# A change to a kernel

A Trainium2 kernel in raw Bass. Each change is traced through the code before it is run; then its result is given, and at the end why.

## The inputs

From the reference program:

~~~python
kernel_name = 'mk_cond_seq_d1_seqx_r2_b93546'
_drawn_inputs = setup_inputs
def setup_inputs(seed: int=0):
    np.random.seed(seed)
    _w = jnp.asarray
    def _rec_inputs():
        import jax
        import jax.numpy as jnp
        _rk = jax.random.key(seed)
        x = -1.528e-05 + 0.9999 * jax.random.normal(jax.random.fold_in(_rk, 1), (8, 512, 1024), jnp.float32)
        _lenS = 512 - jax.random.randint(jax.random.fold_in(_rk, 7), (8,), 0, max(1, 512 // 4) + 1, jnp.int32)
        _lenS2 = 512 - jax.random.randint(jax.random.fold_in(_rk, 8), (8,), 0, max(1, 512 // 4) + 1, jnp.int32)
        itok_B_1_2 = jax.random.randint(jax.random.fold_in(_rk, 11), (8,), 1, 3, jnp.int32)
        return (x, itok_B_1_2)
    x, itok_B_1_2 = _rec_inputs()
    def _L0_cond_setup():
        import jax, jax.numpy as jnp
        import numpy as np
        H = 1024
        K = 512
        R = 3
        B = 8
        S = 1024
        LN_EPS = 1e-05
        key = jax.random.key(seed)
        ks = jax.random.split(key, 8)
        sd_d = 1.0 / np.sqrt(H)
        sd_u = 1.0 / np.sqrt(K)
        return {'role': jax.random.randint(ks[0], (B,), 0, R), 'hidden_states': jax.random.normal(ks[1], (B, S, H), dtype=jnp.float32), 'W_down': jax.random.uniform(ks[2], (R, H, K), jnp.float32, -sd_d, sd_d), 'b_down': jax.random.uniform(ks[3], (R, K), jnp.float32, -sd_d, sd_d), 'W_up': jax.random.uniform(ks[4], (R, K, H), jnp.float32, -sd_u, sd_u), 'b_up': jax.random.uniform(ks[5], (R, H), jnp.float32, -sd_u, sd_u), 'gamma': jnp.ones((R, H), jnp.float32), 'beta': jnp.zeros((R, H), jnp.float32)}
    _L0_cond_all = _L0_cond_setup()
    _L0_cond_in = {k: v for k, v in _L0_cond_all.items() if k in ('W_down', 'b_down', 'W_up', 'b_up', 'gamma', 'beta')}
    del _L0_cond_all
    return {'x': x, 'itok_B_1_2': itok_B_1_2, 'L0_cond_W_down': _L0_cond_in['W_down'], 'L0_cond_b_down': _L0_cond_in['b_down'], 'L0_cond_W_up': _L0_cond_in['W_up'], 'L0_cond_b_up': _L0_cond_in['b_up'], 'L0_cond_gamma': _L0_cond_in['gamma'], 'L0_cond_beta': _L0_cond_in['beta']}
def setup_inputs(seed=0):
    import zlib
    import numpy as np
    out = dict(_drawn_inputs(seed))
    spreads = {'L0_cond_gamma': (1.0, 0.2), 'L0_cond_beta': (0.0, 0.1)}
    factors = {'L0_cond_b_down': 8.0}
    for name, (base, spread) in spreads.items():
        noise = np.random.default_rng([zlib.crc32(name.encode()), seed]).standard_normal(out[name].shape)
        drawn = base * np.exp(spread * noise) if base else spread * noise
        out[name] = jnp.asarray(drawn.astype(out[name].dtype))
    for name, factor in factors.items():
        out[name] = (out[name] * factor).astype(out[name].dtype)
    return out
~~~

## The kernel

This version passes the check below. Lines that stand in the diff are not repeated here, as marked.

~~~python
from contextlib import ExitStack
import concourse.bass as bass
from concourse import mybir
P = 128
LN_EPS = 1e-05
ALU = mybir.AluOpType
ACT = mybir.ActivationFunctionType
F32 = mybir.dt.float32
BF16 = mybir.dt.bfloat16
F32R = mybir.dt.float32r
I32 = mybir.dt.int32
def bass_role_adapter_layernorm(
    nc: bass.Bass,
    x: bass.AP,
    xT: bass.AP,
    roles: bass.AP,
    W_down: bass.AP,
    b_down_cols: bass.AP,
    W_up: bass.AP,
    b_up: bass.AP,
    gamma: bass.AP,
    beta: bass.AP,
    out: bass.AP,
):
    B, S, H = x.shape
    R, _, K = W_down.shape
    HC = H // P
    KC = K // P
    NT = S // P
    NLOAD = 4
# ... lines 31 to 46 stand in the diff
        wd_hi = sb("wd_hi", [P, NLOAD, CPL * K], F32R)
        wd_lo = sb("wd_lo", [P, NLOAD, CPL * K], F32R)
        wu_hi = sb("wu_hi", [P, KC, H], F32R)
        wu_lo = sb("wu_lo", [P, KC, H], F32R)
        h_full = sb("h_full", [P, KC, S], F32)
# ... lines 52 to 60 stand in the diff
        neg_mean = sb("neg_mean", [P, NT], F32)
        neg_mean_scaled = sb("neg_mean_scaled", [P, NT], F32)
# ... lines 63 to 70 stand in the diff
        minus_half = sb("minus_half", [P, 1], F32)
        down_ps = ctx.enter_context(nc.psum_tensor("down_ps", [P, KC, BANK], F32))
# ... lines 73 to 89 stand in the diff
        x_split = sem("x_split")
        wd_split = sem("wd_split")
        wu_split = sem("wu_split")
        h_split = sem("h_split")
        d_part_used = sem("d_part_used")
        down_ready = sem("down_ready")
        up_ready = sem("up_ready")
        last_half_ready = sem("last_half_ready")
        biased = sem("biased")
        summed = sem("summed")
        last_half_summed = sem("last_half_summed")
        half_means_ready = sem("half_means_ready")
# ... lines 102 to 121 stand in the diff
        def is_last(batch):
            return isinstance(batch, int) and batch == B - 1
# ... lines 124 to 194 stand in the diff
            steps(0)
# ... lines 196 to 201 stand in the diff
            sp.wait_ge(last_stored, 16 * HALVES)
        @block.tensor
        def _(pe):
            PASSES = ((wd_hi, x_hi), (wd_hi, x_lo), (wd_lo, x_hi))
            def down(n, c, kc, down_pass, start=False, stop=False):
                wd_part, x_part = PASSES[down_pass]
                return pe.matmul(down_ps[:, kc, :], wd_part[:, n, c * K + kc * P:c * K + (kc + 1) * P],
                                 x_part[:, n, c * S:(c + 1) * S], start=start, stop=stop)
            def up(t, kc, halves=range(HALVES)):
                for h_part, wu_part in ((h_hi, wu_hi), (h_hi, wu_lo), (h_lo, wu_hi)):
                    for i in halves:
                        half = slice(i * BANK, (i + 1) * BANK)
                        mm = pe.matmul(up_ps[:, t % 2, half], h_part[:, kc, t * P:(t + 1) * P], wu_part[:, kc, half],
                                       start=(kc == 0 and h_part is h_hi and wu_part is wu_hi),
                                       stop=(kc == KC - 1 and h_part is h_lo))
                return mm
            def steps(b):
                first = is_first(b)
                if not first:
# ... lines 221 to 234 stand in the diff
                for kc in range(KC):
                    for n in range(NLOAD // 2, NLOAD):
                        if kc == 0:
                            pe.wait_ge(x_split, NLOAD * b + n + 1)
                            pe.wait_ge(wd_split, NLOAD * b + n + 1)
                        for c in range(CPL):
                            for down_pass in range(len(PASSES)):
                                mm = down(n, c, kc, down_pass,
                                          stop=(n == NLOAD - 1 and c == CPL - 1 and down_pass == len(PASSES) - 1))
                    mm.then_inc(down_ready, 1)
# ... lines 245 to 251 stand in the diff
                        for i in range(HALVES):
                            for kc in range(KC):
                                mm = up(t, kc, [i])
                            mm.then_inc(last_half_ready, 1)
                        continue
                    for kc in range(KC):
                        if t == 0:
                            pe.wait_ge(wu_split, KC * b + kc + 1)
                            pe.wait_ge(h_split, KC * b + kc + 1)
                        mm = up(t, kc)
                    mm.then_inc(up_ready, 1)
            pe.wait_ge(zeros_ready, 1)
            for _ in range(WARM_UP):
                pe.matmul(up_ps[:, 0, 0:BANK], squares[:, 0:P], squares[:, 0:BANK], start=True, stop=True)
            steps(0)
            with pe.Fori(1, B - 1) as b:
                steps(b)
            steps(B - 1)
# ... lines 270 to 280 stand in the diff
                else:
# ... lines 282 to 299 stand in the diff
                act.mul(half_means[:, 0:1], half_sums[:, 0:1], -1.0 / H * H ** -0.5).then_inc(half_means_ready, 1)
                act.mul(half_means[:, 1:2], half_sums[:, 0:1], -1.0 / H).then_inc(half_means_ready, 1)
                act.wait_ge(half_means_ready, 2)
                act.wait_ge(last_half_summed, 2)
                act.activation(neg_mean_scaled[:, t:t + 1], half_sums[:, 1:2], ACT.Identity, bias=half_means[:, 0:1],
                               scale=-1.0 / H * H ** -0.5).then_inc(scaled_mean_ready, 1)
# ... lines 306 to 399 stand in the diff
                dve.scalar_tensor_tensor(out=rows[:, t, :], in0=up_ps[:, t % 2, :], scalar=1.0,
                                         in1=rows[:, t, :], op0=ALU.mult, op1=ALU.add,
                                         accum_out=row_sum[:, t:t + 1]).then_inc(summed, 1)
            def sum_last_half(i):
                t, half = NT - 1, slice(i * BANK, (i + 1) * BANK)
                dve.wait_ge(biased, NT * B)
                dve.wait_ge(last_half_ready, i + 1)
# ... lines 407 to 478 stand in the diff
    from concourse.bass_utils import run_bass_kernel_spmd
    x = np.ascontiguousarray(inputs["x"])
    roles = np.ascontiguousarray(inputs["itok_B_1_2"])
    b_down = np.ascontiguousarray(inputs["L0_cond_b_down"])
    R, K = b_down.shape
    arrays = {
        "x": x,
        "xT": np.ascontiguousarray(x.transpose(0, 2, 1)),
        "roles": roles.reshape(1, -1),
        "W_down": np.ascontiguousarray(inputs["L0_cond_W_down"]),
        "b_down_cols": np.ascontiguousarray(b_down.reshape(R, K // P, P).transpose(2, 0, 1).reshape(P, -1)),
        "W_up": np.ascontiguousarray(inputs["L0_cond_W_up"]),
        "b_up": np.ascontiguousarray(inputs["L0_cond_b_up"]),
        "gamma": np.ascontiguousarray(inputs["L0_cond_gamma"]),
        "beta": np.ascontiguousarray(inputs["L0_cond_beta"]),
    }
    nc = bacc.Bacc("TRN2", target_bir_lowering=False, num_devices=1)
    args = [nc.dram_tensor(name, a.shape, mybir.dt.from_np(a.dtype), kind="ExternalInput").ap()
            for name, a in arrays.items()]
    out = nc.dram_tensor("out", x.shape, mybir.dt.from_np(x.dtype), kind="ExternalOutput").ap()
    bass_role_adapter_layernorm(nc, *args, out)
    result = run_bass_kernel_spmd(nc, [arrays], core_ids=[0])
    return result.results[0]["out"]
~~~

## The check

Each version is built for the chip and then run in the instruction-level simulator with its race detector on. The run must end, and the outputs must be finite and agree with the reference within bounds. A version can fail by a data race, a semaphore race, a deadlock, NaN or inf, wrong values, a read of memory that it has not written, or a refusal by the build. The simulator fills memory that was never written with NaN and refuses most reads of bytes that still belong to an earlier tile.

## Change 1, to the kernel above

~~~diff
--- before.py
+++ after.py
@@ -31,16 +31,15 @@
     CPL = HC // NLOAD
     BANK = 512
     HALVES = H // BANK
-    NSTAGE = 2
     WARM_UP = 12
-    assert KC == NLOAD and S == BANK and K == BANK and HALVES == 2 and NT == 4
+    assert KC == NLOAD and S == BANK and K == BANK and HALVES == 2 and NT == 4 and CPL == 2
     with ExitStack() as ctx:
         def sb(name, shape, dt):
             return ctx.enter_context(nc.sbuf_tensor(name, shape, dt))
         def sem(name):
             return ctx.enter_context(nc.semaphore(name))
-        x_stage = sb("x_stage", [P, NSTAGE, CPL * S], F32)
-        wd_stage = sb("wd_stage", [P, NSTAGE, CPL * K], F32)
+        x_stage = sb("x_stage", [P, NLOAD, CPL * S], F32)
+        wd_stage = sb("wd_stage", [P, NLOAD, CPL * K], F32)
         wu_stage = sb("wu_stage", [P, KC, H], F32)
         x_hi = sb("x_hi", [P, NLOAD, CPL * S], F32R)
         x_lo = sb("x_lo", [P, NLOAD, CPL * S], F32R)
@@ -52,9 +51,9 @@
         h_hi = sb("h_hi", [P, KC, S], F32R)
         h_lo = sb("h_lo", [P, KC, S], F32R)
         rows = sb("rows", [P, NT, H], F32)
-        b_up_all = sb("b_up_all", [P, R * H], F32)
-        gamma_all = sb("gamma_all", [P, R * H], F32)
-        beta_all = sb("beta_all", [P, R * H], F32)
+        b_up_row = sb("b_up_row", [P, H], F32)
+        gamma_row = sb("gamma_row", [P, H], F32)
+        beta_row = sb("beta_row", [P, H], F32)
         b_down_all = sb("b_down_all", [P, R * KC], F32)
         roles_sb = sb("roles_sb", [1, B], I32)
         row_sum = sb("row_sum", [P, NT], F32)
@@ -63,8 +62,9 @@
         half_sums = sb("half_sums", [P, HALVES], F32)
         half_means = sb("half_means", [P, 2], F32)
         squares = sb("squares", [P, H], BF16)
-        var = sb("var", [P, NT, HALVES], F32)
-        var_eps = sb("var_eps", [P, NT, 2], F32)
+        var = sb("var", [P, NT], F32)
+        half_var = sb("half_var", [P, HALVES], F32)
+        var_eps = sb("var_eps", [P, NT], F32)
         rstd = sb("rstd", [P, NT], F32)
         eps = sb("eps", [P, 1], F32)
         unused = sb("unused", [P, 1], F32)
@@ -73,17 +73,21 @@
         up_ps = ctx.enter_context(nc.psum_tensor("up_ps", [P, 2, H], F32))
         roles_landed = sem("roles_landed")
         b_down_landed = sem("b_down_landed")
-        params_landed = sem("params_landed")
-        x_landed = [sem(f"x_landed{i}") for i in range(NSTAGE)]
-        wd_landed = [sem(f"wd_landed{i}") for i in range(NSTAGE)]
-        first_chunk_landed = sem("first_chunk_landed")
+        b_up_landed = sem("b_up_landed")
+        gamma_landed = sem("gamma_landed")
+        beta_landed = sem("beta_landed")
+        x_landed = [sem(f"x_landed{i}") for i in range(NLOAD)]
+        wd_landed = [sem(f"wd_landed{i}") for i in range(NLOAD)]
+        first_x_landed = sem("first_x_landed")
+        first_wd_landed = sem("first_wd_landed")
         wu_landed = [sem(f"wu_landed{i}") for i in range(KC)]
         rows_landed = [sem(f"rows_landed{t}") for t in range(NT)]
         stored = [sem(f"stored{t}") for t in range(NT)]
         last_stored = sem("last_stored")
         x_hi_ready = sem("x_hi_ready")
         wd_hi_ready = sem("wd_hi_ready")
-        first_chunk_hi = sem("first_chunk_hi")
+        first_x_hi = sem("first_x_hi")
+        first_wd_hi = sem("first_wd_hi")
         wu_hi_ready = sem("wu_hi_ready")
         h_full_ready = sem("h_full_ready")
         h_hi_ready = sem("h_hi_ready")
@@ -102,20 +106,16 @@
         scaled_mean_ready = sem("scaled_mean_ready")
         mean_ready = sem("mean_ready")
         var_ready = sem("var_ready")
+        half_var_ready = sem("half_var_ready")
         half_var_eps_ready = sem("half_var_eps_ready")
-        params_spread = sem("params_spread")
         zeros_ready = sem("zeros_ready")
         constants_ready = sem("constants_ready")
         var_eps_ready = sem("var_eps_ready")
         rstd_ready = sem("rstd_ready")
         scaled = sem("scaled")
         normed = sem("normed")
-        def landed(batch, i):
-            return 16 * ((NLOAD // NSTAGE) * batch + i // NSTAGE + 1)
         def load_role(eng, batch):
             return eng.value_load(roles_sb[0:1, bass.ds(batch, 1)], min_val=0, max_val=R - 1)
-        params = [(rows[32 * i:32 * i + 1, :, :].rearrange("p t h -> p (t h)")[:, 0:R * H], all_roles, param)
-                  for i, (all_roles, param) in enumerate(((b_up_all, b_up), (gamma_all, gamma), (beta_all, beta)))]
         centred = h_full[:, :, :].rearrange("p (t i) s -> p t (i s)", t=2)
         def is_first(batch):
             return isinstance(batch, int) and batch == 0
@@ -124,71 +124,64 @@
         block = ctx.enter_context(nc.Block())
         @block.sync
         def _(sp):
+            def x_src(batch):
+                return xT[batch].rearrange("(p n c) s -> p n (c s)", n=NLOAD, c=CPL)
+            def wd_src(role):
+                return W_down[role].rearrange("(p n c) k -> p n (c k)", n=NLOAD, c=CPL)
             def load_x_part(batch, i):
-                sp.dma_start(x_stage[:, i % NSTAGE, :],
-                             xT[batch].rearrange("(p n c) s -> p n (c s)", n=NLOAD, c=CPL)[:, i, :]
-                             ).then_inc(x_landed[i % NSTAGE], 16)
+                sp.dma_start(x_stage[:, i, :], x_src(batch)[:, i, :]).then_inc(x_landed[i], 16)
             def load_wd_part(role, i):
-                sp.dma_start(wd_stage[:, i % NSTAGE, :],
-                             W_down[role].rearrange("(p n c) k -> p n (c k)", n=NLOAD, c=CPL)[:, i, :]
-                             ).then_inc(wd_landed[i % NSTAGE], 16)
-            def load_first_wd_part(role):
-                src = W_down[role].rearrange("(p c) k -> p (c k)", c=HC)
-                sp.dma_start(wd_stage[:, 0, 0:K], src[:, 0:K]).then_inc(first_chunk_landed, 16)
-                sp.dma_start(wd_stage[:, 0, K:CPL * K], src[:, K:CPL * K]).then_inc(wd_landed[0], 16)
+                sp.dma_start(wd_stage[:, i, :], wd_src(role)[:, i, :]).then_inc(wd_landed[i], 16)
+            def load_next_part(b, next_role, i):
+                sp.wait_ge(x_split, NLOAD * b + i + 1)
+                load_x_part(b + 1, i)
+                sp.wait_ge(wd_split, NLOAD * b + i + 1)
+                load_wd_part(next_role, i)
             def load_wu_part(role, i):
-                sp.dma_start(wu_stage[:, i, :],
-                             W_up[role, i * P:(i + 1) * P, :]).then_inc(wu_landed[i], 16)
-            def load_rows(batch, t):
-                sp.dma_start(rows[:, t, :], x[batch, t * P:(t + 1) * P, :]).then_inc(rows_landed[t], 16)
+                sp.dma_start(wu_stage[:, i, :], W_up[role, i * P:(i + 1) * P, :]).then_inc(wu_landed[i], 16)
+            def load_rows(b, t):
+                if not is_first(b):
+                    sp.wait_ge(stored[t], 16 * b)
+                sp.dma_start(rows[:, t, :], x[b, t * P:(t + 1) * P, :]).then_inc(rows_landed[t], 16)
+            def load_role_row(row, param, role, landed):
+                sp.dma_start(row[:, :], param[bass.ds(role, 1), :].partition_broadcast(P)).then_inc(landed, 16)
+            def store(b, t):
+                sp.wait_ge(normed, NT * b + t + 1)
+                sp.dma_start(out[b, t * P:(t + 1) * P, :], rows[:, t, :]).then_inc(stored[t], 16)
             def steps(b):
                 first, last = is_first(b), is_last(b)
+                role = load_role(sp, b)
                 if not last:
                     next_role = load_role(sp, b + 1)
-                    for i in range(NSTAGE):
-                        sp.wait_ge(x_split, NLOAD * b + NLOAD - NSTAGE + i + 1)
-                        load_x_part(b + 1, i)
-                        sp.wait_ge(wd_split, NLOAD * b + NLOAD - NSTAGE + i + 1)
-                        load_wd_part(next_role, i)
+                    load_next_part(b, next_role, 0)
                 if first:
-                    sp.wait_ge(params_spread, len(params))
-                for t in range(NT):
-                    if not first:
-                        sp.wait_ge(stored[t], 16 * b)
-                    load_rows(b, t)
-                    if not last and t in (1, 2):
-                        i = NLOAD // 2 + t - 1
-                        sp.wait_ge(x_split, NLOAD * (b + 1) + i - NSTAGE + 1)
-                        load_x_part(b + 1, i)
-                        sp.wait_ge(wd_split, NLOAD * (b + 1) + i - NSTAGE + 1)
-                        load_wd_part(next_role, i)
+                    load_role_row(b_up_row, b_up, role, b_up_landed)
+                load_rows(b, 0)
+                load_rows(b, 1)
+                if not first:
+                    store(b - 1, NT - 1)
+                load_rows(b, 2)
+                load_role_row(gamma_row, gamma, role, gamma_landed)
+                load_role_row(beta_row, beta, role, beta_landed)
+                load_rows(b, 3)
                 if not last:
+                    for i in range(1, NLOAD):
+                        load_next_part(b, next_role, i)
                     for i in range(KC):
                         sp.wait_ge(wu_split, KC * b + i + 1)
                         load_wu_part(next_role, i)
-                for t in range(NT):
-                    if is_last(b) and t == NT - 1:
-                        for i in range(HALVES):
-                            sp.wait_ge(normed, NT * B + i)
-                            half = slice(i * BANK, (i + 1) * BANK)
-                            sp.dma_start(out[b, t * P:(t + 1) * P, half], rows[:, t, half]).then_inc(last_stored, 16)
-                        continue
-                    sp.wait_ge(normed, NT * b + t + 1)
-                    sp.dma_start(out[b, t * P:(t + 1) * P, :], rows[:, t, :]).then_inc(stored[t], 16)
-            sp.dma_start(roles_sb[:, :], roles).then_inc(roles_landed, 16)
-            load_x_part(0, 0)
+                    sp.wait_ge(biased, NT * (b + 1))
+                    load_role_row(b_up_row, b_up, next_role, b_up_landed)
+                for t in range(NT - 1):
+                    store(b, t)
+            sp.dma_start(x_stage[:, 0, 0:S], x_src(0)[:, 0, 0:S]).then_inc(first_x_landed, 16)
+            sp.dma_start(x_stage[:, 0, S:CPL * S], x_src(0)[:, 0, S:CPL * S]).then_inc(x_landed[0], 16)
             sp.wait_ge(roles_landed, 16)
             first_role = load_role(sp, 0)
-            load_first_wd_part(first_role)
-            load_x_part(0, 1)
-            load_wd_part(first_role, 1)
-            sp.dma_start(b_down_all[:, :], b_down_cols).then_inc(b_down_landed, 16)
-            for param_row, _, param in params:
-                sp.dma_start(param_row, param.rearrange("(a r) h -> a (r h)", a=1)).then_inc(params_landed, 16)
-            for i in range(NSTAGE, NLOAD):
-                sp.wait_ge(x_split, i - NSTAGE + 1)
+            sp.dma_start(wd_stage[:, 0, 0:K], wd_src(first_role)[:, 0, 0:K]).then_inc(first_wd_landed, 16)
+            sp.dma_start(wd_stage[:, 0, K:CPL * K], wd_src(first_role)[:, 0, K:CPL * K]).then_inc(wd_landed[0], 16)
+            for i in range(1, NLOAD):
                 load_x_part(0, i)
-                sp.wait_ge(wd_split, i - NSTAGE + 1)
                 load_wd_part(first_role, i)
             for i in range(KC):
                 load_wu_part(first_role, i)
@@ -196,6 +189,10 @@
             with sp.Fori(1, B - 1) as b:
                 steps(b)
             steps(B - 1)
+            for i in range(HALVES):
+                sp.wait_ge(normed, NT * B - 1 + i)
+                half = slice(i * BANK, (i + 1) * BANK)
+                sp.dma_start(out[B - 1, (NT - 1) * P:NT * P, half], rows[:, NT - 1, half]).then_inc(last_stored, 16)
             for t in range(NT - 1):
                 sp.wait_ge(stored[t], 16 * B)
             sp.wait_ge(stored[NT - 1], 16 * (B - 1))
@@ -221,14 +218,19 @@
                     pe.wait_ge(h_split, KC * b)
                 for n in range(NLOAD // 2):
                     parts = NLOAD * b + n + 1
-                    for down_pass, needs in enumerate(((x_hi_ready, wd_hi_ready), (x_split,), (wd_split,))):
-                        first_chunk_apart = first and n == 0 and down_pass == 0
-                        for part_ready in needs:
-                            if not (first_chunk_apart and part_ready is wd_hi_ready):
-                                pe.wait_ge(part_ready, parts)
+                    chunks_apart = first and n == 0
+                    for down_pass in range(len(PASSES)):
+                        if down_pass == 0 and not chunks_apart:
+                            pe.wait_ge(x_hi_ready, parts)
+                            pe.wait_ge(wd_hi_ready, parts)
+                        elif down_pass == 1:
+                            pe.wait_ge(x_split, parts)
+                        elif down_pass == 2:
+                            pe.wait_ge(wd_split, parts)
                         for c in range(CPL):
-                            if first_chunk_apart:
-                                pe.wait_ge(*((first_chunk_hi, 1) if c == 0 else (wd_hi_ready, 1)))
+                            if chunks_apart and down_pass == 0:
+                                pe.wait_ge(*((first_x_hi, 1) if c == 0 else (x_hi_ready, 1)))
+                                pe.wait_ge(*((first_wd_hi, 1) if c == 0 else (wd_hi_ready, 1)))
                             for kc in range(KC):
                                 mm = down(n, c, kc, down_pass, start=(n == 0 and down_pass == 0 and c == 0))
                     mm.then_inc(d_part_used, 1)
@@ -245,7 +247,7 @@
                 for t in range(NT):
                     if t < 2:
                         if not first:
-                            pe.wait_ge(summed, NT * b)
+                            pe.wait_ge(summed, NT * b - 2 + t + 1)
                     else:
                         pe.wait_ge(summed, NT * b + t - 1)
                     if is_last(b) and t == NT - 1:
@@ -270,11 +272,11 @@
         @block.scalar
         def _(act):
             def round_x_part(batch, i):
-                act.wait_ge(x_landed[i % NSTAGE], landed(batch, i))
-                act.copy(x_hi[:, i, :], x_stage[:, i % NSTAGE, :]).then_inc(x_hi_ready, 1)
+                act.wait_ge(x_landed[i], 16 * (batch + 1))
+                act.copy(x_hi[:, i, :], x_stage[:, i, :]).then_inc(x_hi_ready, 1)
             def round_wd_part(batch, i):
-                act.wait_ge(wd_landed[i % NSTAGE], landed(batch, i))
-                act.copy(wd_hi[:, i, :], wd_stage[:, i % NSTAGE, :]).then_inc(wd_hi_ready, 1)
+                act.wait_ge(wd_landed[i], 16 * (batch + 1))
+                act.copy(wd_hi[:, i, :], wd_stage[:, i, :]).then_inc(wd_hi_ready, 1)
             def round_next_part(b, i):
                 if i < NLOAD // 2:
                     act.wait_ge(d_part_used, (NLOAD // 2) * b + i + 1)
@@ -282,18 +284,26 @@
                     act.wait_ge(down_ready, KC * (b + 1))
                 round_x_part(b + 1, i)
                 round_wd_part(b + 1, i)
-            def square_halves(t):
-                for i in range(HALVES):
-                    half = slice(i * BANK, (i + 1) * BANK)
-                    act.activation(squares[:, half], rows[:, t, half], ACT.Square, bias=neg_mean_scaled[:, t:t + 1],
-                                   scale=H ** -0.5, accum_out=var[:, t, i:i + 1]).then_inc(var_ready, 1)
+            def round_wu(b):
+                for i in range(KC):
+                    act.wait_ge(wu_landed[i], 16 * (b + 1))
+                    act.copy(wu_hi[:, i, :], wu_stage[:, i, :]).then_inc(wu_hi_ready, 1)
+            def gelu(b, kc, role):
+                act.wait_ge(down_ready, KC * b + kc + 1)
+                if not is_first(b):
+                    act.wait_ge(normed, NT * b)
+                bias = b_down_all[:, bass.ds(role * KC + kc, 1)]
+                act.activation(h_full[:, kc, :], down_ps[:, kc, :], ACT.Gelu, bias=bias).then_inc(h_full_ready, 1)
+                act.wait_ge(h_full_ready, KC * b + kc + 1)
+                act.copy(h_hi[:, kc, :], h_full[:, kc, :]).then_inc(h_hi_ready, 1)
             def variance(b, t):
                 tiles = NT * b + t + 1
                 act.wait_ge(summed, tiles)
                 act.mul(neg_mean_scaled[:, t:t + 1], row_sum[:, t:t + 1], -1.0 / H * H ** -0.5).then_inc(scaled_mean_ready, 1)
                 act.mul(neg_mean[:, t:t + 1], row_sum[:, t:t + 1], -1.0 / H).then_inc(mean_ready, 1)
                 act.wait_ge(scaled_mean_ready, tiles)
-                square_halves(t)
+                act.activation(squares[:, :], rows[:, t, :], ACT.Square, bias=neg_mean_scaled[:, t:t + 1],
+                               scale=H ** -0.5, accum_out=var[:, t:t + 1]).then_inc(var_ready, 1)
             def last_variance():
                 t = NT - 1
                 act.wait_ge(last_half_summed, 1)
@@ -306,94 +316,105 @@
                 act.activation(neg_mean[:, t:t + 1], half_sums[:, 1:2], ACT.Identity, bias=half_means[:, 1:2],
                                scale=-1.0 / H).then_inc(mean_ready, 1)
                 act.wait_ge(scaled_mean_ready, NT * B)
-                square_halves(t)
+                for i in range(HALVES):
+                    half = slice(i * BANK, (i + 1) * BANK)
+                    act.activation(squares[:, half], rows[:, t, half], ACT.Square, bias=neg_mean_scaled[:, t:t + 1],
+                                   scale=H ** -0.5, accum_out=half_var[:, i:i + 1]).then_inc(half_var_ready, 1)
             def steps(b):
                 first, last = is_first(b), is_last(b)
                 role = load_role(act, b)
                 if not first:
+                    variance(b - 1, NT - 1)
                     act.wait_ge(up_ready, NT * b)
-                for i in range(KC):
-                    act.wait_ge(wu_landed[i], 16 * (b + 1))
-                    act.copy(wu_hi[:, i, :], wu_stage[:, i, :]).then_inc(wu_hi_ready, 1)
-                for kc in range(KC):
-                    act.wait_ge(down_ready, KC * b + kc + 1)
-                    if not first:
-                        act.wait_ge(normed, NT * b)
-                    bias = b_down_all[:, bass.ds(role * KC + kc, 1)]
-                    act.activation(h_full[:, kc, :], down_ps[:, kc, :], ACT.Gelu,
-                                   bias=bias).then_inc(h_full_ready, 1)
-                    act.wait_ge(h_full_ready, KC * b + kc + 1)
-                    act.copy(h_hi[:, kc, :], h_full[:, kc, :]).then_inc(h_hi_ready, 1)
-                    if not last and kc < NLOAD // 2:
-                        round_next_part(b, kc)
+                round_wu(b)
+                gelu(b, 0, role)
                 if not last:
-                    for i in range(NLOAD // 2, NLOAD):
-                        round_next_part(b, i)
-                for t in range(NT):
-                    if last and t == NT - 1:
-                        last_variance()
-                    else:
-                        variance(b, t)
+                    round_next_part(b, 0)
+                gelu(b, 1, role)
+                gelu(b, 2, role)
+                gelu(b, 3, role)
+                if not last:
+                    round_next_part(b, 1)
+                    round_next_part(b, 2)
+                variance(b, 0)
+                if not last:
+                    round_next_part(b, 3)
+                variance(b, 1)
+                variance(b, 2)
+            act.dma_start(roles_sb[:, :], roles).then_inc(roles_landed, 16)
+            act.dma_start(b_down_all[:, :], b_down_cols).then_inc(b_down_landed, 16)
             act.wait_ge(constants_ready, 2)
             act.activation(unused[:, :], eps[:, :], ACT.Gelu)
-            act.wait_ge(roles_landed, 16)
-            round_x_part(0, 0)
-            act.wait_ge(first_chunk_landed, 16)
-            act.copy(wd_hi[:, 0, 0:K], wd_stage[:, 0, 0:K]).then_inc(first_chunk_hi, 1)
-            act.wait_ge(wd_landed[0], landed(0, 0))
+            act.wait_ge(first_x_landed, 16)
+            act.copy(x_hi[:, 0, 0:S], x_stage[:, 0, 0:S]).then_inc(first_x_hi, 1)
+            act.wait_ge(x_landed[0], 16)
+            act.copy(x_hi[:, 0, S:CPL * S], x_stage[:, 0, S:CPL * S]).then_inc(x_hi_ready, 1)
+            act.wait_ge(first_wd_landed, 16)
+            act.copy(wd_hi[:, 0, 0:K], wd_stage[:, 0, 0:K]).then_inc(first_wd_hi, 1)
+            act.wait_ge(wd_landed[0], 16)
             act.copy(wd_hi[:, 0, K:CPL * K], wd_stage[:, 0, K:CPL * K]).then_inc(wd_hi_ready, 1)
             for i in range(1, NLOAD):
                 round_x_part(0, i)
                 round_wd_part(0, i)
+            act.wait_ge(roles_landed, 16)
             act.wait_ge(b_down_landed, 16)
             steps(0)
             with act.Fori(1, B - 1) as b:
                 steps(b)
             steps(B - 1)
+            last_variance()
         @block.gpsimd
         def _(pool):
-            def steps(b):
-                role = load_role(pool, b)
-                for t in range(NT):
-                    pool.wait_ge(params_spread, len(params))
-                    pool.wait_ge(rows_landed[t], 16 * (b + 1))
-                    pool.tensor_tensor(rows[:, t, :], rows[:, t, :], b_up_all[:, bass.ds(role * H, H)],
-                                       ALU.add).then_inc(biased, 1)
-                for t in range(NT):
-                    pool.wait_ge(var_ready, HALVES * (NT * b + t) + 1)
-                    pool.tensor_tensor(var_eps[:, t, 0:1], var[:, t, 0:1], eps[:, :],
-                                       ALU.add).then_inc(half_var_eps_ready, 1)
-                    pool.wait_ge(half_var_eps_ready, NT * b + t + 1)
-                    pool.wait_ge(var_ready, HALVES * (NT * b + t + 1))
-                    pool.tensor_tensor(var_eps[:, t, 1:2], var[:, t, 1:2], var_eps[:, t, 0:1],
-                                       ALU.add).then_inc(var_eps_ready, 1)
-                    pool.wait_ge(var_eps_ready, NT * b + t + 1)
-                    pool.tensor_tensor(rstd[:, t:t + 1], var_eps[:, t, 1:2], minus_half[:, :],
-                                       ALU.pow).then_inc(rstd_ready, 1)
+            def inverse_deviation(b, t):
+                pool.wait_ge(var_ready, NT * b + t + 1)
+                pool.tensor_tensor(var_eps[:, t:t + 1], var[:, t:t + 1], eps[:, :], ALU.add).then_inc(var_eps_ready, 1)
+                pool.wait_ge(var_eps_ready, NT * b + t + 1)
+                pool.tensor_tensor(rstd[:, t:t + 1], var_eps[:, t:t + 1], minus_half[:, :],
+                                   ALU.pow).then_inc(rstd_ready, 1)
+            def last_inverse_deviation():
+                t = NT - 1
+                pool.wait_ge(half_var_ready, 1)
+                pool.tensor_tensor(half_var[:, 0:1], half_var[:, 0:1], eps[:, :], ALU.add).then_inc(half_var_eps_ready, 1)
+                pool.wait_ge(half_var_eps_ready, 1)
+                pool.wait_ge(half_var_ready, HALVES)
+                pool.tensor_tensor(var_eps[:, t:t + 1], half_var[:, 0:1], half_var[:, 1:2],
+                                   ALU.add).then_inc(var_eps_ready, 1)
+                pool.wait_ge(var_eps_ready, NT * B)
+                pool.tensor_tensor(rstd[:, t:t + 1], var_eps[:, t:t + 1], minus_half[:, :],
+                                   ALU.pow).then_inc(rstd_ready, 1)
             pool.memset(eps[:, :], LN_EPS).then_inc(constants_ready, 1)
             pool.memset(minus_half[:, :], -0.5).then_inc(constants_ready, 1)
             pool.wait_ge(constants_ready, 2)
-            pool.wait_ge(params_landed, 16 * len(params))
-            for param_row, all_roles, _ in params:
-                pool.partition_broadcast(all_roles[:, :], param_row).then_inc(params_spread, 1)
-            pool.wait_ge(roles_landed, 16)
-            steps(0)
-            with pool.Fori(1, B - 1) as b:
-                steps(b)
-            steps(B - 1)
+            with pool.Fori(0, B - 1) as b:
+                for t in range(NT):
+                    inverse_deviation(b, t)
+            for t in range(NT - 1):
+                inverse_deviation(B - 1, t)
+            last_inverse_deviation()
         @block.vector
         def _(dve):
             def split_x_part(batch, i):
                 dve.wait_ge(x_hi_ready, NLOAD * batch + i + 1)
-                dve.tensor_tensor(x_lo[:, i, :], x_stage[:, i % NSTAGE, :], x_hi[:, i, :].bitcast(F32),
+                dve.tensor_tensor(x_lo[:, i, :], x_stage[:, i, :], x_hi[:, i, :].bitcast(F32),
                                   ALU.subtract).then_inc(x_split, 1)
             def split_wd_part(batch, i):
                 dve.wait_ge(wd_hi_ready, NLOAD * batch + i + 1)
-                dve.tensor_tensor(wd_lo[:, i, :], wd_stage[:, i % NSTAGE, :], wd_hi[:, i, :].bitcast(F32),
+                dve.tensor_tensor(wd_lo[:, i, :], wd_stage[:, i, :], wd_hi[:, i, :].bitcast(F32),
                                   ALU.subtract).then_inc(wd_split, 1)
-            def split_next_part(b, i):
-                split_x_part(b + 1, i)
-                split_wd_part(b + 1, i)
+            def split_wu(b):
+                for i in range(KC):
+                    dve.wait_ge(wu_hi_ready, KC * b + i + 1)
+                    dve.tensor_tensor(wu_lo[:, i, :], wu_stage[:, i, :], wu_hi[:, i, :].bitcast(F32),
+                                      ALU.subtract).then_inc(wu_split, 1)
+            def split_h(b, kc):
+                dve.wait_ge(h_hi_ready, KC * b + kc + 1)
+                dve.tensor_tensor(h_lo[:, kc, :], h_full[:, kc, :], h_hi[:, kc, :].bitcast(F32),
+                                  ALU.subtract).then_inc(h_split, 1)
+            def bias_tile(b, t):
+                if t == 0:
+                    dve.wait_ge(b_up_landed, 16 * (b + 1))
+                dve.wait_ge(rows_landed[t], 16 * (b + 1))
+                dve.tensor_tensor(rows[:, t, :], rows[:, t, :], b_up_row[:, :], ALU.add).then_inc(biased, 1)
             def sum_tile(b, t):
                 dve.wait_ge(biased, NT * b + t + 1)
                 dve.wait_ge(up_ready, NT * b + t + 1)
@@ -407,72 +428,85 @@
                 dve.scalar_tensor_tensor(out=rows[:, t, half], in0=up_ps[:, t % 2, half], scalar=1.0,
                                          in1=rows[:, t, half], op0=ALU.mult, op1=ALU.add,
                                          accum_out=half_sums[:, i:i + 1]).then_inc(last_half_summed, 1)
-            def centre_tile(b, t, role, halves=(slice(0, H),)):
-                dve.wait_ge(params_spread, len(params))
+            def centre_tile(b, t, halves=(slice(0, H),)):
+                if t == 0:
+                    dve.wait_ge(gamma_landed, 16 * (b + 1))
                 dve.wait_ge(mean_ready, NT * b + t + 1)
                 for half in halves:
                     dve.scalar_tensor_tensor(out=centred[:, t % 2, half], in0=rows[:, t, half],
-                                             scalar=neg_mean[:, t:t + 1],
-                                             in1=gamma_all[:, bass.ds(role * H + half.start, half.stop - half.start)],
+                                             scalar=neg_mean[:, t:t + 1], in1=gamma_row[:, half],
                                              op0=ALU.add, op1=ALU.mult).then_inc(scaled, 1)
-            def finish_tile(b, t, role, halves=(slice(0, H),)):
-                dve.wait_ge(var_ready, HALVES * (NT * b + t + 1))
+            def finish_tile(b, t, halves=(slice(0, H),)):
+                if t == 0:
+                    dve.wait_ge(beta_landed, 16 * (b + 1))
+                if is_last(b) and t == NT - 1:
+                    dve.wait_ge(half_var_ready, HALVES)
+                else:
+                    dve.wait_ge(var_ready, NT * b + t + 1)
                 dve.wait_ge(rstd_ready, NT * b + t + 1)
                 for i, half in enumerate(halves):
                     dve.wait_ge(scaled, NT * b + t + 1 + i)
                     dve.scalar_tensor_tensor(out=rows[:, t, half], in0=centred[:, t % 2, half],
-                                             scalar=rstd[:, t:t + 1],
-                                             in1=beta_all[:, bass.ds(role * H + half.start, half.stop - half.start)],
+                                             scalar=rstd[:, t:t + 1], in1=beta_row[:, half],
                                              op0=ALU.mult, op1=ALU.add).then_inc(normed, 1)
-            def last_tiles(role):
+            def first_half_steps(b):
+                first, last = is_first(b), is_last(b)
+                if not first:
+                    sum_tile(b - 1, NT - 1)
+                    centre_tile(b - 1, NT - 1)
+                    finish_tile(b - 1, NT - 1)
+                split_wu(b)
+                if not first:
+                    for t in range(NT):
+                        bias_tile(b, t)
+                split_h(b, 0)
+                if not last:
+                    split_x_part(b + 1, 0)
+                    split_wd_part(b + 1, 0)
+                for kc in range(1, KC):
+                    split_h(b, kc)
+                if first:
+                    for t in range(NT):
+                        bias_tile(b, t)
+            def steps(b):
+                first_half_steps(b)
+                split_x_part(b + 1, 1)
+                split_wd_part(b + 1, 1)
+                split_x_part(b + 1, 2)
+                sum_tile(b, 0)
+                centre_tile(b, 0)
+                split_wd_part(b + 1, 2)
+                finish_tile(b, 0)
+                sum_tile(b, 1)
+                split_x_part(b + 1, 3)
+                centre_tile(b, 1)
+                split_wd_part(b + 1, 3)
+                finish_tile(b, 1)
+                sum_tile(b, 2)
+                centre_tile(b, 2)
+                finish_tile(b, 2)
+            def last_steps():
                 b, halves = B - 1, [slice(i * BANK, (i + 1) * BANK) for i in range(HALVES)]
+                first_half_steps(b)
                 for t in range(NT - 2):
                     sum_tile(b, t)
-                    centre_tile(b, t, role)
-                    finish_tile(b, t, role)
+                    centre_tile(b, t)
+                    finish_tile(b, t)
                 sum_tile(b, NT - 2)
-                centre_tile(b, NT - 2, role)
+                centre_tile(b, NT - 2)
                 sum_last_half(0)
-                finish_tile(b, NT - 2, role)
+                finish_tile(b, NT - 2)
                 sum_last_half(1)
-                centre_tile(b, NT - 1, role, halves)
-                finish_tile(b, NT - 1, role, halves)
-            def steps(b):
-                first, last = is_first(b), is_last(b)
-                role = load_role(dve, b)
-                for i in range(KC):
-                    dve.wait_ge(wu_hi_ready, KC * b + i + 1)
-                    dve.tensor_tensor(wu_lo[:, i, :], wu_stage[:, i, :], wu_hi[:, i, :].bitcast(F32),
-                                      ALU.subtract).then_inc(wu_split, 1)
-                for kc in range(KC):
-                    dve.wait_ge(h_hi_ready, KC * b + kc + 1)
-                    dve.tensor_tensor(h_lo[:, kc, :], h_full[:, kc, :], h_hi[:, kc, :].bitcast(F32),
-                                      ALU.subtract).then_inc(h_split, 1)
-                    if not last and kc < NLOAD // 2:
-                        split_next_part(b, kc)
-                if last:
-                    last_tiles(role)
-                    return
-                for t in range(NT):
-                    if t < NLOAD // 2:
-                        split_next_part(b, NLOAD // 2 + t)
-                    sum_tile(b, t)
-                    if t > 0:
-                        centre_tile(b, t - 1, role)
-                        finish_tile(b, t - 1, role)
-                centre_tile(b, NT - 1, role)
-                finish_tile(b, NT - 1, role)
+                centre_tile(b, NT - 1, halves)
+                finish_tile(b, NT - 1, halves)
             dve.memset(squares[:, 0:BANK], 0.0).then_inc(zeros_ready, 1)
-            dve.wait_ge(roles_landed, 16)
             for i in range(NLOAD):
                 split_x_part(0, i)
-                if i == 0:
-                    dve.wait_ge(first_chunk_hi, 1)
                 split_wd_part(0, i)
             steps(0)
             with dve.Fori(1, B - 1) as b:
                 steps(b)
-            steps(B - 1)
+            last_steps()
 def kernel(**inputs):
     import numpy as np
     import concourse.bacc as bacc
~~~

### Trace

**1. Hunks, in order.**
- Setup: x_stage and wd_stage grow to NLOAD slots; b_up_all, gamma_all and beta_all become one-role rows; var and var_eps shrink; half_var is new.
- Semaphores: one landing semaphore per stage slot and per parameter row; first_x_* and first_wd_* are added; params_spread and `landed()` are removed.
- SP: loads are reordered, the store of tile 3 moves into the next batch, and the two last half stores move after `steps(B - 1)`.
- PE: first-chunk waits, and the up_ps reuse wait.
- ACT: reordered steps, variance of tile 3 deferred, `last_variance()` after the last batch.
- Pool: only the two constants and the deviations remain.
- DVE: bias moves here, parts are interleaved, and `last_steps` is new.

**2. Space.** Per partition: three stages 48 KiB, six hi/lo buffers 96, h_full/h_hi/h_lo 24, rows 16, role rows 12, squares 2. That is 198 KiB plus small columns. The Trainium skill's SBUF page gives about 208 KiB usable, so it fits.

**3. Stage slots.** Slot i gets one completion of 16 per batch. Batch 0 slot 0 is split: its first half raises first_x_landed, its second x_landed[0] to 16. Batch 1 makes it 32, and `act.wait_ge(x_landed[i], 16 * (batch + 1))` asks for 32. The refill for batch 1 slot 0 waits x_split >= 1, slot 3 waits 4; in batch 1 slot 0 waits 5. DVE's subtract follows ACT's copy through x_hi_ready, so x_split covers both readers.

**4. Does DVE see the first half of x_hi slot 0?** DVE waits x_hi_ready 1, raised by the second copy; its wait on the separate first-chunk semaphore is gone, for wd too. Both copies are on ACT, and the skill describes the ACT queue as strict FIFO. The cumulative counts on x_hi_ready use the same in-order completion. PE waits on both semaphores explicitly. No fault is shown here, though this leans on completion order rather than on a wait.

**5. Role rows.** gamma_row and beta_row for batch b are loaded after `store(b - 1, NT - 1)`, which waits normed NT*b. For b=1 that is 4, meaning every centre and finish of batch 0 is over. b_up_row is reloaded after biased NT*(b+1). Counts 16*(b+1) match: 16, 32, ..., 128. Each writer lands before its reader.

**6. Rows.** `load_rows(1, 0)` waits stored[0] 16, from store(0, 0) at the end of steps(0). Tile 3 is stored in steps(1) before `load_rows(1, 3)`, which waits stored[3] 16. The final wait on stored[3] is 16*7, matching stores for b=1..7.

**7. up_ps reuse.** For b=1, t=0 waits summed 4-2+1=3 (tile 2, same half of up_ps), t=1 waits 4 (tile 3). The new form `NT * b - 2 + t + 1` names exactly the former occupant.

**8. Can the engines block?** Batch 0: ACT does gelu 0, part 0, gelu 1 to 3, parts 1 and 2, variance 0. DVE does split_h 0, part 0, split_h 1 to 3, biases, part 1, x part 2, sum 0. Each DVE need was issued earlier by ACT, and variance 0 needs only summed 1. centre 0, then wd part 2 (already rounded), then finish 0 with Pool's rstd. SP requests parts 1 to 3 after the rows, before waiting on normed. In batch 1 DVE first sums, centres and finishes tile 3 of batch 0, giving normed 4; ACT's variance(0, 3) precedes its gelu, which waits normed 4. SP loads row tile 3 after normed 4, and DVE's bias on it comes later still. The cycle does not close on itself.

**9. centred over h_full.** centre(b, 0) comes after all split_h(b) on DVE, each after h_hi_ready, and waits mean_ready, which ACT raises only after waiting for the summed that DVE's sum_tile(b, 0) raises behind those split_h(b); the next gelu waits normed NT*(b+1). The alias stays protected.

**10. Pool.** `Fori(0, B - 1)` covers batches 0 to 6, then tiles 0 to 2 of batch 7, giving 31 counts of var_eps_ready. The last add makes 32, and `pool.wait_ge(var_eps_ready, NT * B)` asks 32. half_var is written by ACT before Pool reads it through half_var_ready 1 and 2. Operands are all SBUF, which Pool may access.

**11. Are the last half stores behind the last finishes?** SP has `sp.wait_ge(normed, NT * B - 1 + i)`, so 31 for i=0 and 32 for i=1. The removed code waited `NT * B + i`, 32 and 33. Count the increments: tiles 0 to 2 of eight batches give 24; tile 3 of batches 0 to 6, finished in first_half_steps of batches 1 to 7, gives 7. The total is 31 before the last tile. `finish_tile(b, NT - 1, halves)` then raises 32 after half 0 and 33 after half 1.

**12. Consequence.** normed 31 is reached by finish_tile(7, 2). SP already waits for 31 in `store(7, 2)`, so the new wait for i=0 adds nothing. The DMA reads `rows[:, NT - 1, half]` for columns 0 to 511 while DVE still has centre and finish of tile 3 ahead, with sum_last_half(1) between. finish_tile writes those columns and raises 32 afterwards. Could another wait order them? Nothing between the loop and the DMA on SP does: no wait on scaled, rstd_ready or last_half_summed. For i=1 the wait of 32 shows only half 0 finished, while DVE writes columns 512 to 1023 just before 33. Both stores race with DVE's writes.

**13. Weighing.** The run should reach the tail without blocking. There the first half store is unordered with DVE's finish write on every schedule. The output would probably also hold unnormalised values, but the race detector meets the unordered read and write first. Step 4 is a far weaker suspicion. The forecast is a data race on rows, tile 3, in the last batch.

Verdict before the run: it fails with a data race (chance of passing: 4 in 100).

### Result

The version failed with a data race.

~~~text
RaceCondition: Single-core race (core 0)
WRITE(rows) without proper synchronization with prior op READ(rows) that updates last_stored to 16, but this WRITE only waited on last_stored >= 0. The prior op is SDMA packets on HWDGE queue of SP (qSPDynamicHW) engines 0,1,2,3,4,5,6,7,8,9,10,11,12,13,14,15 (#185 on engine 0).
Prior Instruction I-402 :  SP DMACopy wait:S[normed]>=31 out=[dt.float32@out_set+4063232:[[1024, 128], [1, 512]]] in=[dt.float32@rows_set+3072:[[4096, 128], [1, 512]]] queue=qSPDynamicHW mode=Copy oob_is_err=True cce_op=AluOpType.bypass single_packet=False ant_dge_precooked=True  update:S[last_stored]+=16
Current Instruction I-1786 : DVE TensorScalarPtr wait:S[scaled]>=32 out=[dt.float32@rows_set+3072:[[4096, 128], [1, 512]]] in=[dt.float32@h_full_set+1024:[[2048, 128], [1, 512]], dt.float32@rstd_set+3:[[4, 128], [1, 1]], dt.float32@beta_row_set:[[1024, 128], [1, 512]]] op0=AluOpType.mult reverse0=False op1=AluOpType.add reverse1=False apply_transpose=False is_tensor_scalar_addr=False is_scalar_tensor_tensor=True is_tensor_tensor_scan=False negate_second_output=False  update:S[normed]++1
~~~

## Trying a fix

Steps 11 and 12 found it: the store I-402 waits normed >= 31, which finish_tile(7, 2) raises, while the write I-1786 of the same half of `rows` raises normed to 32. The waits have to be 32 and 33, one more for each half; last_stored has no part in the cure.

~~~diff
--- before.py
+++ after.py
@@ -191,5 +191,5 @@
             steps(B - 1)
             for i in range(HALVES):
-                sp.wait_ge(normed, NT * B - 1 + i)
+                sp.wait_ge(normed, NT * B + i)
                 half = slice(i * BANK, (i + 1) * BANK)
                 sp.dma_start(out[B - 1, (NT - 1) * P:NT * P, half], rows[:, NT - 1, half]).then_inc(last_stored, 16)
~~~

With `NT * B + i` the two stores wait for 32 and 33, the counts that DVE raises after finishing half 0 and half 1, and 33 is the final total, so neither wait can block. No space or other count changes. The remaining risk is a second fault hidden by the first: the missing first-chunk waits of step 4, or the interleaved order of the engines. The run got as far as the tail without a report of either. Chance of passing: 90 in 100.

The patched version passed the check.

The patched version passed (not run on a chip), so in the simulator the waits for 32 and 33 order each half store after the DVE write of its half. The patch cures the fault: the one line serves both stores, and no further order is added. It takes back the changed threshold alone; the store loop stays after `steps(B - 1)`, and the rest of the change is kept. No other printed wait shows the same slip.

## Why change 1 failed

Where nothing else orders a store after the last write of its bytes, it may wait for no less than the count that this write raises. The kernel before the change kept that rule: its last stores waited for `NT * B + i`, the counts that the two halves of the last tile raise. The rewritten threshold fell one short for both halves.

A chip would be harmed too (not run): SP and DVE are ordered only by semaphores, so the DMA can send bytes from before the normalisation.

The trace in hindsight. The forecast was right. Step 11 decided it by counting `normed`, and step 12 matched the counts to the two stores; the message shows the first of these pairs. Step 4 is loose in one detail: the DVE wait that the diff removes, on `first_chunk_hi`, was for wd only, and x had no such wait before. The patched version keeps the first-chunk copies without separate DVE waits and passes, so the simulator accepts step 4's reliance on in-order ACT completion; that settles nothing about the chip. The same pass bears out the no-deadlock reading of step 8 and the `up_ps` counts of step 7 in the simulator. Whether the output would hold unnormalised values, as step 13 expects, was not shown by a run.

To carry over. When the last stores move out of a loop and their wait threshold is rewritten, count every increment of the semaphore up to the one that the last write of the stored bytes raises, and check that each split half waits for at least its own increment, unless another wait orders it.
